# A change to a kernel

A Trainium2 kernel in raw Bass. Each change is traced through the code before it is run; then its result is given, and at the end why.

## The kernel

This version passes the check below. Parts that the changes do not touch are left out, as marked.

~~~python
from contextlib import ExitStack
import numpy as np
import concourse.bass as bass
from concourse import mybir
F32 = mybir.dt.float32
F32R = mybir.dt.float32r
BF16 = mybir.dt.bfloat16
I32 = mybir.dt.int32
ALU = mybir.AluOpType
ACT = mybir.ActivationFunctionType
AX = mybir.AxisListType.X
P = 128
B, T, D = 2, 512, 256
KD = D // P
HK, VR, DH = 16, 2, 128
C = 32
S = T // P
NT = B * S
BLK = (2 + VR) * DH
QKVZ = BLK + VR * DH
HC = VR * NT
W = HK * HC
FF = 1024
LN_EPS, L2_EPS, RMS_EPS = 1e-5, 1e-6, 1e-6
NEG_EG, EG, KDEC, BETA, EL = range(5)
KINDS = 5
HEADS, KVH, HD = 16, 4, 16
REP = HEADS // KVH
SLOT = 32
TT = B * T // P
QT = T // P
EXPERTS = 8
# ... lines 33 to 35 left out
class Signal:
    def __init__(self, nc, name, per=1, unit=1):
        self.sem, self.per, self.unit = nc.alloc_semaphore(name, num=min(nc.free_semaphores)), per, unit
    def __call__(self, i=None, k=0):
        return self.sem, self.unit * (k * self.per + (self.per if i is None else i + 1))
def signals(nc, table):
    return {name: Signal(nc, name, abs(per), 1 if per > 0 else 16) for name, per in table.items()}
# ... lines 43 to 50 left out
        self.engine, self.sig, self.n = engine, sig, 0
# ... lines 52 to 56 left out
def staged(nc, stage):
    return lambda n, shape, dt=F32: stage.enter_context(nc.sbuf_tensor(n, shape, dt))
# ... lines 59 to 61 left out
        at = next(stream, None)
# ... lines 63 to 68 left out
        at = next(stream, None)
        if at is not None:
            due.append((max(start + at, piece[0]), n, start, stream))
def build(nc, known, a, out):
    bank, pair = psum(nc)
    sb = lambda n, shape, dt=F32: nc.alloc_sbuf_tensor(n, shape, dt)
    dram = lambda n, shape: nc.dram_tensor(n, shape, F32, kind="Internal").ap()
    outer = ExitStack()
    m = {}
# ... lines 78 to 83 stand in the diff
    m["up_d"], m["down_d"] = dram("up_d", [P, KD, 2 * FF]), dram("down_d", [P, FF // P, D])
    m["up1_d"], m["down1_d"] = dram("up1_d", [P, KD, FF]), dram("down1_d", [P, FF // P, D])
    c = constants(nc)
    with ExitStack() as stage:
        gdn(nc, a, c, pair, bank, staged(nc, stage), dram, m)
    sb = staged(nc, outer)
    m["xn"], m["gates"], m["aon"] = sb("l1_xn", [P, TT, D]), sb("gsc", [P, TT, EXPERTS]), sb("aon", [P, TT, D])
    m["l1w2T"] = sb("l1w2T", [P, 8, D], F32R)
# ... lines 92 to 98 stand in the diff
        with ExitStack() as first:
            lm = staged(nc, first)
            t = layer1_in(nc, a, c, pair, bank, am, lm, m)
# ... lines 102 to 108 left out
PREP = {"px": -B, "pwba": -1, "psmall": -3, "pcw": -1, "cwp": 1, "cwe": 1, "iota": 2, "const": 15, "pln": 3 + NT, "prs": 1, "pxTp": NT, "pxT": NT, "pba": 1, "pgate": 9, "pact": 4, "pgsum": 1, "pgT": 1, "pgp": 5, "pg_d": -6}
# ... lines 110 to 117 left out
def prep(s, a, c, bank, m, wide, more, small, ints, rows):
    xa, xT, tab, half = m["yacc"], m["xT"], m["tab"], c["half"]
    bn, mv, rs = m["stats"]
    part, col, *t = [ints[:, i * P:(i + 1) * P].bitcast(I32) for i in range(8)]
    wba, xn = small[:, 0:128].rearrange("p (k n) -> p k n", k=KD), wide.rearrange("p (n d) -> p n d", n=NT)
# ... lines 123 to 129 left out
    def on_sync(sp):
        yield START["x"]
        for b in range(B):
            sp.dma_start(xa[:, b * S:(b + 1) * S, :], a["L0_attn_x"][b].rearrange("(q p) d -> p q d", p=P)).then_inc(s["px"].sem, 16)
# ... lines 134 to 140 left out
    def on_gpsimd(pool):
# ... lines 142 to 147 left out
        pool.tensor_tensor(rs[:, 0:NT], rs[:, 0:NT], c["neghalf"][:, 0:NT], ALU.pow).then_inc(s["prs"].sem, 1)
    def on_vector(v):
# ... lines 150 to 153 left out
        ch.step(v.tensor_tensor(c["ident"][:, :], part[:, :], col[:, :], ALU.is_equal))
        ch.step(v.tensor_copy(c["identb"][:, :], c["ident"][:, :]))
        ch.step(v.tensor_tensor(c["tri"][:, :], col[:, :], part[:, :], ALU.is_ge))
        ch.step(v.tensor_scalar(c["later"][:, :], c["tri"][:, :], 1.0, 1e30, ALU.subtract, ALU.mult))
# ... lines 158 to 160 left out
        for name in ("lo16",):
            low, high = t[4], t[3]
# ... lines 163 to 244 left out
        pe.matmul(bank[2][:, W:2 * W], c["ones"][:, :], g[:, :], start=True, stop=True).then_inc(s["pgsum"].sem, 1)
# ... lines 246 to 250 left out
    def on_scalar(act):
# ... lines 252 to 255 left out
        act.dma_start(alog[:, :], a["L0_attn_A_log"].partition_broadcast(P)).then_inc(s["psmall"].sem, 16)
# ... lines 257 to 267 left out
        act.activation(tm[:, :], tm[:, :], ACT.Exp, scale=-1.0).then_inc(s["pact"].sem, 1)
# ... lines 269 to 278 left out
    return {"sp": on_sync, "pool": on_gpsimd, "v": on_vector, "pe": on_tensor, "act": on_scalar}
TURN = 69.84
FSTEP = 7.32
# ... lines 282 to 322 left out
START = {
    "x": -358.07, "iota": -200.25, "small": -196.15, "const": -176.65, "q1in": 273.29, "q1out": 286.68, "fill": -63.99, "fill2": 35.07, "q0r": -108.49, "q0p": -40.98,
    "tb": -319.89, "px": -176.65, "prs": -200.25, "xn": -176.65, "xTp": -672.62, "xT": -24.66, "pba": 8.49, "abeta": -4.67, "ba": -39.9, "asp": -4.67, "sp1": -39.9, "asp2": -4.67,
    "sp2": -0.17, "pgs": -110.17, "gc": -0.17, "pgT": -110.17, "gp": -0.17, "atab": -4.67, "neg": -0.17, "g_d": -71.66, "qin": -373.76, "qin2": -104.04, "qc": -25.98, "qr": -7.16,
# ... lines 327 to 332 stand in the diff
        "proj": 8, "Ep": 4, "kTp": 2, "KK": 2, "qTp": 2, "QK": 2, "vTp": 4, "P16p": 1, "T16p": 1, "P32p": 1, "TU32p": 1, "P64p": 2, "U64p": 2,
        "zp": 4, "KSp": 6, "TR": 8, "SU": 6, "AV": 8, "oTp": 4, "wout": 4,
        "tap0": 8, "Y": 8, "Eexp": 4, "sqk": 2, "kt": 2, "sqq": 2, "P16": 1, "P32": 1, "T32": 1, "P64": 2, "U64": 2, "vn": 4, "z": 4, "QS": 6, "V2": 6, "V0": 8, "ssq": 4, "oT": 4,
# ... lines 336 to 343 stand in the diff
        return sb(n, shape, dt)
    rounded = lambda n, where, shape: nc.alloc_sbuf_tensor_at(n, shape, F32R, offset=base[where])
    many = lambda n, count, shape: [placed(f"{n}{i}", shape) for i in range(count)]
# ... lines 347 to 353 stand in the diff
    UB = many("UB", 2, [P, HC, P])
    sq, junk = placed("sq", [P, 2, 512]), sb("junk", [P, B, VR * DH])
    nk, nrm, ink, nq = (sb(n, [P, NT]) for n in ("nk", "nrm", "ink", "nq"))
    nqe, skd = many("nqe", 3, [P, NT]), many("skd", 3, [P, VR, NT])
    sk, nsk = sb("sk", [P, VR, NT]), sb("nsk", [P, VR, NT])
    blk, tb = sb("blk", [P, 272]), sb("tb", [P, 272])
# ... lines 360 to 377 left out
    wide = lambda b_: b_[:, :].rearrange("p (m i) -> p m i", i=2 * C)
    GR64, LAST = 64, HK - 1
    line = lambda t: t[tuple([slice(None)] * len(t.shape))].rearrange({3: "p a b -> p (a b)", 4: "p a b c -> p (a b c)", 2: "p a -> p a"}[len(t.shape)])
    gsum, gsc, gth = (sb("q" + n, [P, 6, 16], dt) for n, dt in (("sum", F32), ("scale", BF16), ("thr", F32)))
    s2, rt = sb("q_s2", [P, 6]), sb("f0_r", [P, TT])
    bits = int(np.float32(1e-8).view(np.uint32))
    least = float(np.uint32((bits + 0x7FFF + (bits >> 16 & 1)) & 0xFFFF0000).view(np.float32))
    raw = [line(t)[:, i * 1024:(i + 1) * 1024] for t in (A[1], vn[1], og) for i in range(2)]
    wb = [line(Yk[1]).bitcast(BF16)[:, i * 1024:(i + 1) * 1024] for i in range(2)] + [line(UB[1]).bitcast(BF16)[:, i * 1024:(i + 1) * 1024] for i in range(4)]
    tern, low = ([line(t).bitcast(BF16)[:, i * 1024:(i + 1) * 1024] for i in range(2)] for t in (kt[1], Yq[1]))
    magn, sign = ([line(t).bitcast(BF16)[:, i * 2048 + u * 1024:i * 2048 + (u + 1) * 1024] for t in (A[1], vn[1]) for i in range(2)] for u in range(2))
# ... lines 389 to 395 stand in the diff
    f0x = [[rounded(f"f0_x_{part}{b}", where, [P, KD, S, P]) for b, where in enumerate(homes)] for part, homes in (("hi", ("GL", "Tf")), ("lo", ("GR", "P4")))]
    down_r = [rounded(f"f0_down{i}", where, [P, 4, D]) for i, where in enumerate(("wv", "sq"))]
    low_r = [rounded(f"f0_low{i}", where, [P, 4, 512]) for i, where in enumerate(("E", "CM", "A0", "vn0"))]
    high_r = [rounded(f"f0_high_{where}", where, [P, n * 512]) for where, n in (("Yk0", 2), ("P2", 1), ("Ud", 1))]
    high = [line(t)[:, i * 512:(i + 1) * 512] for t, n in ((f0x[0][0], 2), (f0x[1][0], 2), (high_r[0], 2), (high_r[1], 1), (high_r[2], 1), (gate_r, 4), (up_r[0], 2), (up_r[1], 2)) for i in range(n)]
    rest = lambda n: low_r[n // 4][:, n % 4, :]
    hid = [line(t) for t in (E, CM, A[0], vn[0])]
    f0hs, f0sq = ([line(Yv)[:, (2 * i + u) * 512:(2 * i + u + 1) * 512] for u in range(2)] for i in range(2))
    f0acc = [t512[:, :], line(Td)]
# ... lines 405 to 408 left out
    at = lambda k: FIRST if k == 0 else FINAL if k == LAST else AT
    lane = lambda i: (i // 2, i % 2, (i % 2) * S + i // 2)
    both = lambda t, q: t[:, q:NT:S]
    pair3 = pair[1][:, :, :].rearrange("p b (q t) -> p (b q) t", t=P)
    def sp_rows(sp, k):
# ... lines 414 to 421 left out
    def sp_weights(sp, k):
# ... lines 423 to 439 left out
        if k:
            sp.wait_ge(*s["wo"](0, k - 1))
        sp.dma_start(wo[k % 2][:, :, :], Wo[:, k, :, :]).then_inc(s["wo"].sem, 16)
    def sp_blocks(sp, k):
# ... lines 444 to 505 left out
                ins = pe.transpose(bank[2 + half][:, u * P:(u + 1) * P], tiles(Y(t, k))[:, 4 * half + u, :], c["ident"][:, :])
# ... lines 507 to 548 left out
    def pe_inverse(pe, k):
        b2, b3 = bank[2], bank[3]
# ... lines 551 to 589 left out
        for j in range(8):
            low, up = lower(1, b2, j), upper(0, b3, j)
# ... lines 592 to 626 left out
                ins.then_inc(s["KSp"].sem, 1)
# ... lines 628 to 855 left out
    def v_key(v, k):
# ... lines 857 to 886 left out
    def v_query(v, k):
# ... lines 888 to 904 left out
    def v_value(v, k):
# ... lines 906 to 909 left out
    def v_inverse(v, k):
# ... lines 911 to 955 left out
        for lo, hi in (quarters[2:4], quarters[0:2]):
# ... lines 957 to 960 left out
    def v_recur(v, k):
# ... lines 962 to 982 left out
                    v.tensor_tensor(St[:, b, :, :], Sd[:, b, :, :], pS, ALU.add).then_inc(s["S"].sem, 1)
# ... lines 984 to 986 left out
                    v.tensor_copy(St[:, b, :, :], pS).then_inc(s["S"].sem, 1)
# ... lines 988 to 999 left out
    def v_finish(v, k):
# ... lines 1001 to 1009 left out
            v.scalar_tensor_tensor(ss[:, q, :, :], ss[:, q, :, :], 1.0 / DH, both(nqe[k % 3], q).unsqueeze(2).to_broadcast([P, B, VR]), ALU.mult, ALU.add).then_inc(s["ms"].sem, 1)
# ... lines 1011 to 1016 left out
    def pool_key(pool, k):
# ... lines 1018 to 1027 left out
    def pool_inverse(pool, k):
# ... lines 1029 to 1035 left out
    def pool_recur(pool, k):
# ... lines 1037 to 1049 left out
    def pool_finish(pool, k):
# ... lines 1051 to 1054 left out
            pool.tensor_tensor(rn[:, q, :, :], ss[:, q, :, :], c["neghalf"][:, 0:B * VR].rearrange("p (b h) -> p b h", b=B), ALU.pow).then_inc(s["rn"].sem, 1)
# ... lines 1056 to 1059 left out
    def sp_ternary(sp):
# ... lines 1061 to 1070 left out
    def v_units(v):
# ... lines 1072 to 1086 left out
    def v_ternary(v):
        ch = Chain(v, s["qthr"])
        for i in range(3):
# ... lines 1090 to 1096 left out
            for g in (2 * i, 2 * i + 1):
                yield START["qr"] + GROUPS[2 * i + 1] + 0.5 + 0.5 * (g % 2)
                v.tensor_tensor(in_groups(magn[g]), in_groups(magn[g]), over_group(gth, g), ALU.is_gt).then_inc(s["qcmp"].sem, 1)
    def pool_ternary(pool):
        ch = Chain(pool, s["qpool"])
        for g in range(6):
# ... lines 1103 to 1105 left out
            pool.wait_ge(*s["qcmp"](g))
# ... lines 1107 to 1117 left out
    def pe_turned_weights(pe):
        for g in range(6):
# ... lines 1120 to 1126 left out
            ins.then_inc(s["qtp"].sem, 1)
    def act_turned_weights(act):
        for g in range(6):
            yield START["qe"] + GROUPS[g]
            out = s["qout0" if g % 2 == 0 else "qout1"]
            act.wait_ge(*s["qtp"](g))
            if g >= 2:
                act.wait_ge(*out(g // 2 - 1))
            act.copy(turned[g % 2], bank[4 + g % 2].bitcast(BF16)).then_inc(s["qtc"].sem, 1)
# ... lines 1136 to 1140 left out
    def sp_second(sp):
        yield START["q1in"]
        sp.wait_ge(*s["TR"](7, LAST - 1))
        sp.dma_start(line(UB[0]).rearrange("p (t d) -> p t d", d=D), a["L1_ffn_w1"].rearrange("(t p) d -> p t d", p=P)).then_inc(s["qin1"].sem, 16)
        sp.wait_ge(*s["KSp"](5, LAST - 1))
        sp.wait_ge(*s["SU"](5, LAST - 1))
        for i in range(2):
            sp.dma_start(raw1[2 + i], a["L1_ffn_w2"][i * P:(i + 1) * P, :]).then_inc(s["qin2"].sem, 16)
# ... lines 1149 to 1154 stand in the diff
                yield START["r1"] + 2 * i + u
                if u == 0:
                    v.wait_ge(*s[f"qin{i + 1}"]())
                v.tensor_reduce(s2[:, 2 * i + u:2 * i + u + 1], raw1[2 * i + u], AX, ALU.add, apply_absolute_value=True).then_inc(s["abs1"].sem, 1)
# ... lines 1159 to 1161 left out
        v.tensor_reduce(s2[:, 4:6], total, AX, ALU.add).then_inc(s["thr1"].sem, 1)
        v.wait_ge(*s["thr1"](0))
        v.tensor_scalar(s2[:, 0:2], s2[:, 4:6], 1.0 / (FF * D), 0.7, ALU.mult, ALU.mult).then_inc(s["thr1"].sem, 1)
# ... lines 1165 to 1186 stand in the diff
            else:
# ... lines 1188 to 1201 stand in the diff
                act.dma_start(m["up1_d"][:, :, (g - 6) * 512:(g - 5) * 512], raw1[g - 6].rearrange("p (k f) -> p k f", k=KD)).then_inc(out.sem, 16)
            else:
                act.dma_start(m["down1_d"][:, :, (g - 8) * P:(g - 7) * P], raw1[g - 6].rearrange("p (f d) -> p f d", d=P)).then_inc(out.sem, 16)
    def sp_forward(sp):
# ... lines 1206 to 1208 left out
        sp.wait_ge(*s["proj"](3, LAST))
        sp.dma_start(gate_r[:, :, :].bitcast(F32), m["up_d"][:, :, 0:FF]).then_inc(s["f0wg"].sem, 16)
        sp.wait_ge(*s["KSp"](5, LAST - 2))
        sp.dma_start(up_r[0][:, :].bitcast(F32), m["up_d"][:, 0, FF:2 * FF]).then_inc(s["f0wu"].sem, 16)
        sp.wait_ge(*s["SU"](5, LAST - 2))
        sp.dma_start(up_r[1][:, :].bitcast(F32), m["up_d"][:, 1, FF:2 * FF]).then_inc(s["f0wu"].sem, 16)
        sp.wait_ge(*s["nqs"](0, LAST))
# ... lines 1216 to 1221 stand in the diff
            yield START["f0"] + FSTEP * n
            if n == 0:
                pe.wait_ge(*s["f0wg"]())
                pe.wait_ge(*s["f0wu"]())
                pe.wait_ge(*s["vn"](3, LAST))
            elif n == 1:
                pe.wait_ge(*s["U64"](1, LAST))
            else:
                pe.wait_ge(*s["f0h"](n - 2))
            if f == 0:
                pe.wait_ge(*s["f0xhi"](b))
                pe.wait_ge(*s["f0xlo"](b))
            for i in range(2):
                for d in range(KD):
                    for u in range(2):
                        ins = pe.matmul(pair[n % 2][:, i, :], up_f[2 * i + d][:, f * P:(f + 1) * P], f0x[u][b][:, d, :, :], start=(d + u == 0), stop=(d + u == KD))
# ... lines 1238 to 1250 stand in the diff
                    pe.wait_ge(*s["f0h"](14 + b))
                for f in range(8):
                    if t == 0:
                        pe.wait_ge(*s["f0rest"](8 * b + f))
                    for i, part in enumerate((high[8 * b + f], rest(8 * b + f))):
                        ins = pe.matmul(bank[2 * b + t // 2][:, t % 2 * D:(t % 2 + 1) * D], part[:, t * P:(t + 1) * P], down_r[f // 4][:, f % 4, :], start=(f + i == 0), stop=(f + i == 8))
                if t % 2:
                    ins.then_inc(s["f0dn"].sem, 1)
    def act_forward(act):
        for n in range(16):
            yield START["f0"] + FSTEP * (n + 1)
            act.wait_ge(*s["f0hid"](2 * n))
            if n == 0:
                act.wait_ge(*s["vTp"](3, LAST))
            elif n >= 2:
                act.wait_ge(*s["f0h"](n - 2))
            act.activation(f0hs[n % 2], pair[n % 2][:, 0, :], ACT.Silu).then_inc(s["f0act"].sem, 1)
            yield START["f0"] + FSTEP * (n + 1.7)
            act.wait_ge(*s["f0h"](n))
            if n == 0:
                act.wait_ge(*s["sub"](17, LAST))
            elif n == 8:
                act.wait_ge(*s["P32p"](0, LAST))
                act.wait_ge(*s["U16"](0, LAST))
            elif n % 8 > 2:
                act.wait_ge(*s["f0acc"](n - 3 - n // 8))
            elif n > 8:
                act.wait_ge(*s["f0acc"](6))
            act.activation(f0sq[n % 2] if n % 8 else f0acc[n // 8], hidden(n), ACT.Square).then_inc(s["f0sq"].sem, 1)
    part_time = lambda n: START["f0"] + FSTEP * (9.5 + .8 * n if n < 8 else 16.1 + (n - 8) / 16)
    def act_down_parts(act):
        for n in range(16):
            yield part_time(n)
            if n < 4 or n >= 8:
                act.wait_ge(*s["f0hid"](15 if n < 8 else 31))
            elif n < 6:
                act.wait_ge(*s["QK"](1, LAST))
            else:
                act.wait_ge(*s["TU32p"](0, LAST))
                act.wait_ge(*s["UBd"](0, LAST))
            act.wait_ge(*s["f0h"](n))
            act.copy(high[n], hidden(n)).then_inc(s["f0high"].sem, 1)
    def v_down_parts(v):
        for n in range(16):
            yield part_time(n) + 1.0
            v.wait_ge(*s["f0high"](n))
            v.wait_ge(*s["f0sq"](n))
            v.tensor_tensor(rest(n), hidden(n), high[n].bitcast(F32), ALU.subtract).then_inc(s["f0rest"].sem, 1)
    def pool_parts(pool):
        for b in range(B):
            yield START[f"f0x{b}"]
            if b == 0:
                pool.wait_ge(*s["Ep"](3, LAST))
            else:
                pool.wait_ge(*s["U64p"](1, LAST))
            hi, lo, x = f0x[0][b], f0x[1][b], xT[:, :, b * S:(b + 1) * S, :]
            pool.tensor_copy(hi[:, :, :, :], x).then_inc(s["f0xhi"].sem, 1)
            pool.wait_ge(*s["f0xhi"](b))
            yield START[f"f0x{b}"] + 2.0
            pool.tensor_tensor(lo[:, :, :, :], x, hi[:, :, :, :].bitcast(F32), ALU.subtract).then_inc(s["f0xlo"].sem, 1)
    def pool_forward(pool):
        for n in range(16):
            if n % 8:
                yield START["f0"] + FSTEP * (n + 2)
                pool.wait_ge(*s["f0sq"](n))
                if n % 8 > 1:
# ... lines 1317 to 1325 stand in the diff
            v.wait_ge(*s["f0act"](n))
            v.wait_ge(*s["f0hid"](2 * n + 1))
            if n == 4:
                v.wait_ge(*s["P64p"](1, LAST))
                v.wait_ge(*s["cm_out"](1, LAST))
            elif n == 8:
                v.wait_ge(*s["AV"](7, LAST - 1))
# ... lines 1333 to 1353 stand in the diff
        pool.memset(GL[:, :, :], 1.0).then_inc(s["zero"].sem, 1)
        pool.memset(GR[:, :, :], -1.0).then_inc(s["zero"].sem, 1)
# ... lines 1356 to 1358 left out
        pool.memset(UB[0][:, :, :], 0.0).then_inc(s["zero"].sem, 1)
        yield START["fill1"]
# ... lines 1361 to 1367 stand in the diff
        streams(pe, (pe_decays, pe_key, pe_query, pe_value, pe_inverse, pe_z, pe_recur, pe_finish), (start["pe"], pe_turned_weights), (pe_forward, pe_second))
    on_sync(nc.sync)
# ... lines 1370 to 1378 left out
def pe_turned(pe, s, tag, c, bank, src, t, dst_free):
    if t >= 2:
        pe.wait_ge(*s[dst_free](t - 2))
    for k in range(KD):
        ins = pe.transpose(bank[t % 2][:, k * P:(k + 1) * P], src[:, t, k * P:(k + 1) * P], c["ident"][:, :])
# ... lines 1384 to 1405 stand in the diff
    qkv = lambda i: pair[1 + i % 2]
    half = lambda i, k: qkv(i)[:, :, 0:QK * HD].rearrange("p t (h e two) -> p t h e two", e=HD // 2, two=2)[:, :, :, :, k]
# ... lines 1408 to 1438 stand in the diff
                if i == 0:
                    v.wait_ge(*s["cs"]())
# ... lines 1441 to 1448 left out
                v.tensor_tensor(qk[:, two(i), :, 1:HD:2], ro[2][:, :, :, :], ro[3][:, :, :, :], ALU.add).then_inc(s["rope"].sem, 1)
            for j in (i - 2, i - 1):
                n = 1 if j == i - 2 else 0
                if 0 <= j < QT:
                    v.wait_ge(*s["part"](part_at(j, n)))
                    v.tensor_tensor(flat[:, two(j), :], flat[:, two(j), :], parts[:, n, two(j), :], ALU.subtract).then_inc(s["sub"].sem, 1)
# ... lines 1455 to 1460 left out
        for i in range(4 * QT):
            t, g = divmod(i, KVH)
            v.wait_ge(*s["sc"](i))
            v.tensor_reduce(mx[:, t, g:g + 1], bank[i % 2][:, 0:(t + 1) * P], AX, ALU.max).then_inc(s["mx"].sem, 1)
    order = [(j, n) for i in range(QT + 2) for j, n in ((i - 2, 2), (i - 1, 1), (i, 0)) if 0 <= j < QT]
# ... lines 1466 to 1480 stand in the diff
            if i == 0:
                act.wait_ge(*s["slots"](0))
            if i < QT:
                act.wait_ge(*s["ro"](i))
                for u in range(2):
                    act.activation(vp[:, 2 * i + u, :, 0:HD], qkv(i)[:, u, QK * HD:QK * HD + KVH * HD].rearrange("p (g e) -> p g e", g=KVH),
                                   ACT.Copy, scale=r8[:, 2 * i + u:2 * i + u + 1]).then_inc(s["vp"].sem, 1)
            for j, n in ((i - 2, 2), (i - 1, 1), (i, 0)):
                if 0 <= j < QT:
                    if n == 0:
                        act.wait_ge(*s["rope"](j))
# ... lines 1492 to 1499 stand in the diff
        for n in range(10, 15):
            act_hidden(act, n)
        for u in range(2):
# ... lines 1503 to 1511 stand in the diff
        act.activation(h1[:, f, b * T:(b + 1) * T], bank[6 + n % 2][:, :], ACT.Gelu, bias=b1[:, f:f + 1]).then_inc(s["h1"].sem, 1)
    def pe_hidden(pe, n):
# ... lines 1514 to 1518 left out
        if n >= 2:
            pe.wait_ge(*s["h1"](n - 2))
        for i, x in enumerate(x_part):
            for k in range(KD):
# ... lines 1523 to 1530 stand in the diff
        for u in range(2):
            for k in range(KD):
                ins = pe.matmul(qkv(i)[:, u, 0:384], xT[:, k, 2 * i + u, :], wqkv[:, k, :], start=(k == 0), stop=(k == KD - 1))
            ins.then_inc(s["qkv"].sem, 1)
# ... lines 1535 to 1541 stand in the diff
        for n in range(7):
            pe_hidden(pe, n)
        pe_keys(pe, 0)
# ... lines 1545 to 1552 left out
        pe.wait_ge(*s["xTe"]())
# ... lines 1554 to 1572 left out
    def pe_first_max(pe, i):
# ... lines 1574 to 1576 left out
            pe.wait_ge(*s["qTe"](g // 2))
        if i >= 2:
            pe.wait_ge(*s["mx"](i - 2))
# ... lines 1580 to 1594 stand in the diff
        pool.tensor_tensor(r8[:, :], r8[:, :], c["neghalf"][:, 0:TT], ALU.pow).then_inc(s["r"].sem, 1)
        pool.wait_ge(*s["r"]())
        of_token = r8[:, :].unsqueeze(2).to_broadcast([P, TT, HD // 2])
        for w, wr in ((cos, csr), (sin, snr)):
# ... lines 1599 to 1601 left out
            ins.then_inc(s["cs"].sem, 1)
        pool.wait_ge(*s["xTe"]())
        for k in range(KD):
            pool.tensor_copy(x_part[0][:, k, :, :], xT[:, k, :, :]).then_inc(s["xhi"].sem, 1)
        for k in range(KD):
            pool.wait_ge(*s["xhi"](k))
            pool.tensor_tensor(x_part[1][:, k, :, :], xT[:, k, :, :], x_part[0][:, k, :, :].bitcast(F32), ALU.subtract).then_inc(s["xlo"].sem, 1)
        pool.wait_ge(*s["slots"](1))
        pool.memset(ks[:, :, :, USED:USED + 3], 1.0).then_inc(s["slots"].sem, 1)
        pool.memset(vp[:, :, :, HD:HD + 1], 1.0).then_inc(s["slots"].sem, 1)
# ... lines 1612 to 1614 left out
        pool.affine_select(out=by_query[:, :], in_=by_query[:, :], compare_op=ALU.is_ge, fill=-1e30, base=0, pattern=[[-1, P]], channel_multiplier=1).then_inc(s["masks"].sem, 1)
        pool.affine_select(out=by_key[:, :], in_=by_key[:, :], compare_op=ALU.is_ge, fill=-1e30, base=0, pattern=[[1, P]], channel_multiplier=-1).then_inc(s["masks"].sem, 1)
# ... lines 1617 to 1640 left out
def attention(nc, c, pair, bank, am, m, t_):
    N = B * REP
    s = signals(nc, {"qs": N - 2, "turn": 4 * N - 2, "turned": 4 * N - 2, "sc": 4 * QT, "mx": 4 * QT, "nm": 6, "e": 2 * QT, "ex": 2 * QT, "pv": QT, "oTe": 1, "oTt": 1, "rec": 1, "on": 1, "hhi": 1, "hlo": 1})
    h1, (h_hi, h_lo) = m["h1"], m["h1_part"]
    parts, qs0, kT, vp, by_query, by_key = (t_[n] for n in ("parts", "qs", "kT", "vp", "by_query", "by_key"))
    yacc, b2, aon = m["yacc"], m["b2"], m["aon"]
# ... lines 1647 to 1655 left out
    def pool_slots(pool, r):
        j, b = divmod(r, B)
        yield ATTN["slot"]
        if r >= 2:
            pool.wait_ge(*s["turn"](2 * second(r - 2) + 1))
# ... lines 1661 to 1670 left out
        ins.then_inc(s["turn"].sem, 1)
# ... lines 1672 to 1693 left out
            pe.matmul(top[i % 2][:, width - P:width], c["identb"][:, :], by_query[:, :], start=False, stop=True, skip_group_check=True).then_inc(s["sc"].sem, 1)
# ... lines 1695 to 1807 left out
def experts(nc, a, c, pair, bank, am, m, out):
    s = signals(nc, {"w13": -4, "w2": -1, "aot": TT, "aoe": TT, "wo": TT, "xm": TT, "y0": TT, "sq": TT, "ms": 1, "r": 1, "hx": TT, "mTt": TT, "mTe": TT, "gate": 1, "down1": QT, "y1": QT,
                     "gt": 15, "g3": 1, "bf": 2, "hid": 2 * B * EXPERTS, "act": B * EXPERTS, "h": B * EXPERTS, "part": 2 * B * EXPERTS, "sum": 4 * B * EXPERTS, "out": -B})
    xn, yacc, sc, aon, h1_part = m["xn"], m["yacc"], m["gates"], m["aon"], m["h1_part"]
    wo, gw, mn, w2T = (m[n] for n in ("l1_wo", "gw", "mn", "l1w2T"))
    hT, hx, r8, junk = am("l1_hT", [P, KD, TT, P]), am("hx", [P, TT, D]), am("r8m", [P, TT]), am("junk2", [P, D])
# ... lines 1814 to 1817 left out
    before = am("before", [P, EXPERTS, EXPERTS])
    NE = TT * EXPERTS
    over = lambda x: x[:, :].unsqueeze(2).to_broadcast([P, TT, EXPERTS])
# ... lines 1821 to 1825 left out
                sp.dma_start(w13[:, k, i, :, :], a["L1_attn_" + name][:, k * P:(k + 1) * P, :].rearrange("e p i -> p e i")).then_inc(s["w13"].sem, 16)
# ... lines 1827 to 1840 left out
        pool.tensor_tensor(r8[:, :], r8[:, :], c["neghalf"][:, 0:TT], ALU.pow).then_inc(s["r"].sem, 1)
# ... lines 1842 to 1877 left out
                ins.then_inc(s["wo"].sem, 1)
# ... lines 1879 to 1950 left out
        v.tensor_scalar(r8[:, :], r8[:, :], 1.0 / D, LN_EPS, ALU.mult, ALU.add).then_inc(s["ms"].sem, 1)
# ... lines 1952 to 2009 left out
~~~

## The check

Each version is built for the chip and then run in the instruction-level simulator with its race detector on. The run must end, and the outputs must be finite and agree with the reference within bounds. A version can fail by a data race, a semaphore race, a deadlock, NaN or inf, wrong values, a read of memory that it has not written, or a refusal by the build. The simulator fills memory that was never written with NaN and refuses most reads of bytes that still belong to an earlier tile.

## Change 1, to the kernel above

~~~diff
--- before.py
+++ after.py
@@ -78,6 +78,8 @@
     m["yacc"] = sb("yacc", [P, NT, D])
     m["xT"] = sb("xT", [P, KD, NT, P])
     m["tab"] = sb("tab", [P, HK, KINDS, VR, NT])
+    m["q_odd"] = sb("q_odd", [P, B, T])
+    m["an"], m["b1"] = sb("an", [P, KD]), sb("b1", [P, FF // P])
     m["nw"], m["cwall"] = sb("nw", [P, 1]), sb("cwall", [P, (2 + VR) * HK, 4])
     m["stats"] = sb("bn", [P, NT, 6]), sb("mv", [P, NT, 2]), sb("rs", [P, 16])
     m["g_d"] = nc.dram_tensor("g_d", [3, HK, HC * P], BF16, kind="Internal").ap()
@@ -92,7 +94,7 @@
     h1_at = nc.sbuf_base
     m["h1"] = sb("h1", [P, FF // P, B * T])
     m["h1_part"] = sb("h1_hi", [P, FF // P, B * T], F32R), nc.alloc_sbuf_tensor_at("h1_lo", [P, FF // P, B * T], F32R, offset=h1_at)
-    m["b1"], m["b2"] = sb("b1", [P, FF // P]), sb("b2", [P, D])
+    m["b2"] = sb("b2", [P, D])
     m["l1_wo"], m["gw"], m["mn"] = sb("l1_wo", [P, KD, D]), sb("gw", [P, KD, EXPERTS]), sb("mn", [P, KD])
     with ExitStack() as stage:
         am = staged(nc, stage)
@@ -327,6 +329,12 @@
     "qm": -26.73, "qg": -3.78, "q0m": -25.93, "q0g": -25.84, "qp": 14.71, "qt": 15.85, "qe": 34.55, "r1": 122.43, "q1s": 149.81, "q1t": 154.36, "q1c": 181.13, "q1p": 19.51,
     "q1tp": 187.62, "q1e": 661.37, "f0x0": 54.06, "f0x1": 63.06, "f0in": 253.76, "f0": 63.31, "f0y": 539.42, "fill1": 99.2, "cwp": -336.22, "cwe": -39.9,
 }
+SECOND = {"low": (169.5, 175.1, 176.9, 188.0), "turn": (185.0, 186.5, 188.6, 193.5), "keep": (186.0, 187.0, 188.0, 189.0), "load": 280.0, "scale": 160.0, "ms": (184.2, 187.0)}
+def later(m):
+    line = m["q_odd"][:, :, :].rearrange("p a b -> p (a b)")
+    wide = KD * (D + 2 * KVH * HD)
+    ropes = line[:, wide:wide + QT * HD].rearrange("p (w q e) -> p w q e", w=2, q=QT)
+    return line[:, 0:wide].rearrange("p (k n) -> p k n", k=KD), [ropes[:, w, :, :] for w in range(2)], m["an"], m["b1"]
 def gdn(nc, a, c, pair, bank, sb, dram, m):
     s = signals(nc, {
         "wqk": -2, "wv": -1, "wz": -1, "wo": -1, "gl": -2, "cm_out": -2, "blk": -8, "tu_out": -1, "base": -8,
@@ -336,8 +344,9 @@
         "tap": 24, "nks": 1, "norm": 4, "skd": 1, "nqs": 1, "nqe": 1, "CM": 2, "AT": 2, "sub": 18, "U0": 1, "T16": 1, "U16": 1, "U32": 1, "R": 6, "S": 6, "og": 8, "red": 4, "ms": 4, "y": 4,
         "nE": 2, "nrm": 1, "TU0": 1, "UBd": 1, "Tf": 1, "Sd": 4, "osz": 8, "rn": 4, "ogn": 4, "zero": 6, "tb0": 2,
         "qinA": -1, "qinB": -1, "qinC": -1, "qin1": -1, "qin2": -2, "qcast": 6, "qabs": 6, "qsign": 6, "qthr": 12, "qcmp": 10, "qpool": 24, "qlow": 4, "qtp": 10, "qtc": 10, "qout0": -5, "qout1": -5, "abs1": 4, "sum1": 1, "thr1": 3,
-        "f0wg": -1, "f0wu": -2, "f0w2": -2, "f0hid": 32, "f0xhi": 2, "f0xlo": 2, "f0act": 16, "f0h": 16, "f0sq": 16, "f0acc": 14, "f0ss": 1, "f0ms": 1, "f0r": 1, "f0dn": 4, "f0high": 16, "f0rest": 16, "f0y": 8} | PREP)
+        "f0wg": -1, "f0wu": -2, "f0w2": -2, "f0hid": 32, "f0xhi": 2, "f0xlo": 2, "f0act": 16, "f0h": 16, "f0sq": 16, "f0acc": 14, "f0ss": 2, "f0ms": 2, "f0r": 2, "l1w": -3, "l1an": -KD, "l1c": -2, "l1b": -FF // P, "wq": KD, "st": B, "ag": B, "va": B, "rs": 1, "f0dn": 4, "f0high": 16, "f0rest": 16, "f0y": 8} | PREP)
     tab, cw, xT, yacc = m["tab"], m["cwall"], m["xT"], m["yacc"]
+    bn, mv, rs = m["stats"]
     base = {}
     def placed(n, shape, dt=F32):
         base[n] = nc.sbuf_base
@@ -347,7 +356,7 @@
     wqk, wv = placed("wqk", [P, 2, KD, BLK]), placed("wv", [P, KD, BLK])
     wz, wo = sb("wz", [P, KD, VR * DH]), many("wo", 2, [P, VR, D])
     GL, GR = placed("GL", [6, HC, P], BF16), placed("GR", [6, HC, P], BF16)
-    Yk, Yq, Yv = many("Yk", 3, [P, B, T]), many("Yq", 2, [P, B, T]), sb("Yv", [P, VR, B, T])
+    Yk, Yq, Yv = many("Yk", 3, [P, B, T]), [placed("Yq0", [P, B, T]), m["q_odd"]], sb("Yv", [P, VR, B, T])
     kt, vn = many("kt", 3, [P, NT, DH]), many("vn", 2, [P, NT, VR, DH])
     E, CM, A = placed("E", [P, VR, NT, P]), placed("CM", [P, VR, NT, P]), many("A", 2, [P, VR, NT, P])
     Td, Ud, P2, Tf, P4 = (placed(n, [P, HC, w]) for n, w in (("Td", C), ("Ud", C), ("P2", C), ("Tf", 2 * C), ("P4", 2 * C)))
@@ -389,7 +398,9 @@
     magn, sign = magn + tern, sign + low
     turned = [line(Yk[2]), line(kt[2])]
     raw1 = [line(UB[0])[:, i * 1024:(i + 1) * 1024] for i in range(2)] + [line(Yk[2]), line(kt[2])]
-    tern1, low1 = (line(Yq[0]).bitcast(BF16)[:, i * 1024:(i + 1) * 1024] for i in range(2))
+    low1 = [line(Yq[0]).bitcast(BF16)[:, i * 1024:(i + 1) * 1024] for i in range(2)]
+    tern1 = [line(UB[1]).bitcast(BF16)[:, i * 1024:(i + 1) * 1024] for i in range(4)]
+    wqkv, ropes, an, b1 = later(m)
     gate_r = rounded("f0_gate", "wqk", [P, KD, FF])
     up_r = [rounded(f"f0_up{d}", where, [P, FF]) for d, where in enumerate(("Yk1", "kt1"))]
     up_f = [gate_r[:, k, :] for k in range(KD)] + [t[:, :] for t in up_r]
@@ -1149,6 +1160,26 @@
         yield START["q1out"]
         sp.wait_ge(*s["qout0"]())
         sp.wait_ge(*s["qout1"]())
+    def sp_ahead(sp):
+        yield SECOND["load"]
+        sp.wait_ge(*s["KSp"](5, LAST))
+        for name, c0, c1 in (("w_q", 0, D), ("w_k", D, D + KVH * HD), ("w_v", D + KVH * HD, D + 2 * KVH * HD)):
+            sp.dma_start(wqkv[:, :, c0:c1], a["L1_attn_" + name].rearrange("(k p) n -> p k n", p=P)).then_inc(s["l1w"].sem, 16)
+        for k in range(KD):
+            sp.dma_start(an[:, k:k + 1], a["L1_attn_attn_norm_w"][k * P:(k + 1) * P].rearrange("(p o) -> p o", o=1)).then_inc(s["l1an"].sem, 16)
+        for table, name in zip(ropes, ("rope_cos", "rope_sin")):
+            sp.dma_start(table, a[name].rearrange("(q p) e -> p q e", p=P)).then_inc(s["l1c"].sem, 16)
+        for f in range(FF // P):
+            sp.dma_start(b1[:, f:f + 1], a["L1_ffn_b1"][f * P:(f + 1) * P].rearrange("(p o) -> p o", o=1)).then_inc(s["l1b"].sem, 16)
+        sp.wait_ge(*s["l1c"]())
+        sp.wait_ge(*s["l1b"]())
+    def pool_ahead(pool):
+        for k in range(KD):
+            yield START["f0"] + FSTEP * (17.5 + k)
+            if k == 0:
+                pool.wait_ge(*s["l1w"]())
+                pool.wait_ge(*s["l1an"]())
+            pool.tensor_scalar(wqkv[:, k, :], wqkv[:, k, :], an[:, k:k + 1], None, ALU.mult).then_inc(s["wq"].sem, 1)
     def v_second(v):
         for i in range(2):
             for u in range(2):
@@ -1165,22 +1196,20 @@
         v.wait_ge(*s["thr1"](1))
         v.tensor_scalar(s2[:, 2:4], s2[:, 0:2], -1.0, None, ALU.mult).then_inc(s["thr1"].sem, 1)
         for g in range(6, 10):
-            i = (g - 6) // 2
-            yield START["q1c"] + 4.0 * (g - 6)
-            v.wait_ge(*(s["qcmp"](g - 1) if g > 6 else s["thr1"](2)))
-            v.tensor_scalar(low1, raw1[g - 6], s2[:, 2 + i:3 + i], None, ALU.is_le).then_inc(s["qlow"].sem, 1)
-            yield START["q1c"] + 4.0 * (g - 6) + 1.0
+            i, lo, out = (g - 6) // 2, low1[g % 2], tern1[g - 6]
+            yield SECOND["low"][g - 6]
+            v.wait_ge(*(s["qcmp"](g - 2) if g > 7 else s["thr1"](2)))
+            v.tensor_scalar(lo, raw1[g - 6], s2[:, 2 + i:3 + i], None, ALU.is_le).then_inc(s["qlow"].sem, 1)
+            yield SECOND["low"][g - 6] + 0.1
             v.wait_ge(*s["qlow"](g - 6))
-            if g > 6:
-                v.wait_ge(*s["qtp"](g - 1))
-            v.scalar_tensor_tensor(tern1, raw1[g - 6], s2[:, i:i + 1], low1, ALU.is_ge, ALU.subtract).then_inc(s["qcmp"].sem, 1)
+            v.scalar_tensor_tensor(out, raw1[g - 6], s2[:, i:i + 1], lo, ALU.is_ge, ALU.subtract).then_inc(s["qcmp"].sem, 1)
     def pe_second(pe):
         yield START["q1s"]
         pe.wait_ge(*s["abs1"]())
         pe.wait_ge(*s["V0"](7, LAST))
         pe.matmul(bank[6][:, 0:4], c["ones"][:, :], s2[:, 0:4], start=True, stop=True).then_inc(s["sum1"].sem, 1)
         for g in range(6, 10):
-            yield START["q1tp"] + 4.0 * (g - 6)
+            yield SECOND["turn"][g - 6]
             pe.wait_ge(*s["qcmp"](g))
             if g < 8:
                 pe.wait_ge(*s["og"](6 + g % 2, LAST))
@@ -1188,14 +1217,14 @@
                 pe.wait_ge(*s["qtc"](g - 2))
             for u in range(8):
                 at = (u % 4 * 2 + u // 4) if g < 8 else u
-                ins = pe.transpose(bank[4 + g % 2].bitcast(BF16)[:, u * P:(u + 1) * P], tern1[:, at * P:(at + 1) * P], c["identb"][:, :])
+                ins = pe.transpose(bank[4 + g % 2].bitcast(BF16)[:, u * P:(u + 1) * P], tern1[g - 6][:, at * P:(at + 1) * P], c["identb"][:, :])
             ins.then_inc(s["qtp"].sem, 1)
     def act_second(act):
         for g in range(6, 10):
-            yield START["q1e"] + 4.0 * (g - 6)
+            yield SECOND["keep"][g - 6]
             out = s["qout0" if g % 2 == 0 else "qout1"]
             act.wait_ge(*s["qtp"](g))
-            act.wait_ge(*out(g // 2 - 1))
+            act.wait_ge(*out(2))
             act.copy(raw1[g - 6], bank[4 + g % 2].bitcast(BF16)).then_inc(s["qtc"].sem, 1)
             act.wait_ge(*s["qtc"](g))
             if g < 8:
@@ -1216,6 +1245,7 @@
         sp.dma_start(down_r[1][:, :, :].bitcast(F32), m["down_d"][:, 4:8, :]).then_inc(s["f0w2"].sem, 16)
         sp.wait_ge(*s["proj"](7, LAST))
         sp.dma_start(down_r[0][:, :, :].bitcast(F32), m["down_d"][:, 0:4, :]).then_inc(s["f0w2"].sem, 16)
+    sums_at = lambda b: bank[6][:, 8 + b * QT:8 + (b + 1) * QT]
     def pe_forward(pe):
         for n in range(16):
             b, f = divmod(n, 8)
@@ -1238,13 +1268,13 @@
                 ins.then_inc(s["f0hid"].sem, 1)
         pe.wait_ge(*s["f0w2"]())
         for b in range(B):
-            if b:
-                yield START["f0"] + FSTEP * 17
-                pe.wait_ge(*s["f0acc"]())
-                for t in range(TT):
-                    ins = pe.matmul(bank[2][:, t:t + 1], f0acc[t // QT][:, t % QT * P:(t % QT + 1) * P], c["ones"][:, 0:1], start=True, stop=True)
-                ins.then_inc(s["f0ss"].sem, 1)
-                pe.wait_ge(*s["f0ms"]())
+            yield START["f0"] + FSTEP * (16.4 if b == 0 else 17)
+            pe.wait_ge(*s["f0acc"](6 + 7 * b))
+            if b == 0:
+                pe.wait_ge(*s["thr1"](0))
+            for t in range(QT):
+                ins = pe.matmul(sums_at(b)[:, t:t + 1], f0acc[b][:, t * P:(t + 1) * P], c["ones"][:, 0:1], start=True, stop=True)
+            ins.then_inc(s["f0ss"].sem, 1)
             for t in range(QT):
                 yield START["f0"] + FSTEP * (16.5 + b + t / 5)
                 if t == 0:
@@ -1317,9 +1347,12 @@
                     pool.wait_ge(*s["f0acc"](n - 2 - n // 8))
                 acc = f0acc[n // 8]
                 pool.tensor_tensor(acc, acc, f0sq[n % 2], ALU.add).then_inc(s["f0acc"].sem, 1)
-        yield START["f0"] + FSTEP * 18
-        pool.wait_ge(*s["f0ms"]())
-        pool.tensor_tensor(rt[:, :], rt[:, :], c["neghalf"][:, 0:TT], ALU.pow).then_inc(s["f0r"].sem, 1)
+        for b in range(B):
+            yield START["f0"] + FSTEP * (17 + 2 * b)
+            pool.wait_ge(*s["f0ms"](b))
+            pool.tensor_tensor(rt[:, b * QT:(b + 1) * QT], rt[:, b * QT:(b + 1) * QT], c["neghalf"][:, 0:QT], ALU.pow).then_inc(s["f0r"].sem, 1)
+        pool.wait_ge(*s["va"](0))
+        pool.tensor_tensor(rs[:, 0:QT], rs[:, 0:QT], c["neghalf"][:, 0:QT], ALU.pow).then_inc(s["rs"].sem, 1)
     def v_forward(v):
         for n in range(16):
             yield START["f0"] + FSTEP * (n + 1.3)
@@ -1333,21 +1366,35 @@
             elif n == 12:
                 v.wait_ge(*s["TR"](1, LAST - 1))
             v.tensor_tensor(hidden(n), f0hs[n % 2], pair[n % 2][:, 1, :], ALU.mult).then_inc(s["f0h"].sem, 1)
-        yield START["f0"] + FSTEP * 17
-        v.wait_ge(*s["f0ss"]())
-        v.tensor_scalar(rt[:, :], bank[2][:, 0:TT], 1.0 / FF, float(np.finfo(np.float32).eps), ALU.mult, ALU.add).then_inc(s["f0ms"].sem, 1)
         yield START["f0y"]
-        v.wait_ge(*s["f0r"]())
         v.wait_ge(*s["y"](3, LAST))
-        for t in range(TT):
-            v.wait_ge(*s["f0dn"](t // 2))
-            v.scalar_tensor_tensor(yacc[:, t, :], bank[t // 2][:, t % 2 * D:(t % 2 + 1) * D], rt[:, t:t + 1], yacc[:, t, :], ALU.mult, ALU.add).then_inc(s["f0y"].sem, 1)
+        for b in range(B):
+            v.wait_ge(*s["f0r"](b))
+            for i in range(2):
+                v.wait_ge(*s["f0dn"](2 * b + i))
+                for t in (b * QT + 2 * i, b * QT + 2 * i + 1):
+                    v.scalar_tensor_tensor(yacc[:, t, :], bank[t // 2][:, t % 2 * D:(t % 2 + 1) * D], rt[:, t:t + 1], yacc[:, t, :], ALU.mult, ALU.add).then_inc(s["f0y"].sem, 1)
+                v.wait_ge(*s["f0y"](b * QT + 2 * i + 1))
+                for t in (b * QT + 2 * i, b * QT + 2 * i + 1):
+                    ins = v.bn_stats(bn[:, t, :], yacc[:, t, :])
+            ins.then_inc(s["st"].sem, 1)
+            v.wait_ge(*s["st"](b))
+            for t in range(b * QT, (b + 1) * QT):
+                ins = v.bn_aggr(mv[:, t, :], bn[:, t, :])
+            ins.then_inc(s["ag"].sem, 1)
+            v.wait_ge(*s["ag"](b))
+            v.tensor_scalar(rs[:, b * QT:(b + 1) * QT], mv[:, b * QT:(b + 1) * QT, 1], LN_EPS, None, ALU.add).then_inc(s["va"].sem, 1)
+    def v_factors(v):
+        for b in range(B):
+            yield SECOND["ms"][b]
+            v.wait_ge(*s["f0ss"](b))
+            v.tensor_scalar(rt[:, b * QT:(b + 1) * QT], sums_at(b), 1.0 / FF, float(np.finfo(np.float32).eps), ALU.mult, ALU.add).then_inc(s["f0ms"].sem, 1)
     def streams(engine, kinds, first, last):
         in_order([(TURN * k, f(engine, k)) for k in range(HK) for f in kinds] + [(0.0, f(engine)) for f in first] + [(TURN * LAST, f(engine)) for f in last])
     def on_sync(sp):
-        streams(sp, (sp_rows, sp_weights, sp_blocks), (start["sp"], sp_ternary), (sp_forward, sp_second))
+        streams(sp, (sp_rows, sp_weights, sp_blocks), (start["sp"], sp_ternary), (sp_forward, sp_second, sp_ahead))
     def on_vector(v):
-        streams(v, (v_key, v_query, v_value, v_inverse, v_recur, v_finish), (start["v"], v_units, v_ternary), (v_forward, v_down_parts, v_second))
+        streams(v, (v_key, v_query, v_value, v_inverse, v_recur, v_finish), (start["v"], v_units, v_ternary), (v_forward, v_down_parts, v_factors, v_second))
     def pool_fill(pool):
         yield START["fill"]
         pool.wait_ge(*s["pln"]())
@@ -1361,7 +1408,7 @@
         pool.wait_ge(*s["qtp"](5))
         pool.memset(UB[1][:, :, :], 0.0).then_inc(s["zero"].sem, 1)
     def on_gpsimd(pool):
-        streams(pool, (pool_key, pool_inverse, pool_recur, pool_finish), (start["pool"], pool_fill, pool_ternary), (pool_parts, pool_forward))
+        streams(pool, (pool_key, pool_inverse, pool_recur, pool_finish), (start["pool"], pool_fill, pool_ternary), (pool_parts, pool_forward, pool_ahead))
     def on_scalar(act):
         streams(act, (act_decays, act_key, act_query, act_value, act_inverse, act_z, act_recur, act_finish), (start["act"], act_cast, act_magnitude, act_sign, act_turned_weights), (act_forward, act_down_parts, act_second))
     def on_tensor(pe):
@@ -1384,22 +1431,21 @@
     ins.then_inc(s[tag].sem, 1)
 QK = HEADS + KVH
 def layer1_in(nc, a, c, pair, bank, am, lm, m):
-    s = signals(nc, {"l1w": -3, "l1an": -KD, "l1s": -5, "l1b": -FF // P, "l1wo": -1, "l1gw": -1, "st": 1, "ag": 1, "va": 1, "rs": 1, "x": TT, "ms": 2, "r": 1, "cs": 3, "wq": KD,
+    s = signals(nc, {"l1s": -1 - KD, "l1wo": -1, "l1gw": -1, "rs": 1, "x": TT, "ms": 2, "r": 1, "cs": 3,
                      "xTt": TT, "xTe": TT, "qkv": TT, "ro": QT, "vp": TT, "rope": QT, "xhi": KD, "xlo": KD, "part": 3 * QT, "sub": 2 * QT, "slots": 5, "masks": 4, "ks": QT,
                      "kTt": 4, "kTa": 2, "kTe": 2, "sc": 4 * QT, "mx": 4 * QT, "slot": 2, "qTt": 2, "qTe": 2, "f1w": -2, "hid": 16, "h1": 16})
     xa, xn, xT = m["yacc"], m["xn"], m["xT"]
     bn, mv, rs = m["stats"]
-    h1, w2T, b1, b2, wo, gw, mn = (m[n] for n in ("h1", "l1w2T", "b1", "b2", "l1_wo", "gw", "mn"))
+    h1, w2T, b2, wo, gw, mn = (m[n] for n in ("h1", "l1w2T", "b2", "l1_wo", "gw", "mn"))
+    wqkv, (cos, sin), an, b1 = later(m)
     parts, vp, qs = am("qk_parts", [P, 3, TT, QK * HD], BF16), am("vp", [P, TT, KVH, SLOT]), am("qs", [P, TT, KVH, P], BF16)
     kT, qT = am("kT", [P, KVH, TT, P], BF16), am("qTm0", [P, KVH, QT, P], BF16)
     mx = am("mx0", [P, QT, KVH])
     seats = lambda b, part: parts[:, part, b * QT:(b + 1) * QT, 0:D].rearrange("p t (g j e) -> p t g j e", g=KVH, j=REP)[:, :, :, 0, :]
     by_query, by_key = am("by_query", [P, P], BF16), am("by_key", [P, P], BF16)
     w1T, x_part = lm("l1w1T", [P, KD, FF], F32R), [lm(f"x_{n}", [P, KD, TT, P], F32R) for n in ("hi", "lo")]
-    wqkv = lm("wqkv", [P, KD, D + 2 * KVH * HD])
-    cos, sin = lm("cos", [P, QT, HD // 2]), lm("sin", [P, QT, HD // 2])
     csr, snr = lm("cos_r", [P, TT, HD // 2]), lm("sin_r", [P, TT, HD // 2])
-    an, r8 = lm("an", [P, KD]), lm("r8", [P, TT])
+    r8 = lm("r8", [P, TT])
     qk, ks = lm("qk", [P, TT, QK, HD]), lm("ks", [P, TT, KVH, P], BF16)
     ro = [lm(f"ro{i}", [P, 2, QK, HD // 2]) for i in range(4)]
     two = lambda i: slice(2 * i, 2 * i + 2)
@@ -1408,31 +1454,26 @@
     turns = lambda w, i: w[:, two(i), :].unsqueeze(2).to_broadcast([P, 2, QK, HD // 2])
     flat = qk[:, :, :, :].rearrange("p t h e -> p t (h e)")
     def on_sync(sp):
-        for name, c0, c1 in (("w_q", 0, D), ("w_k", D, D + KVH * HD), ("w_v", D + KVH * HD, D + 2 * KVH * HD)):
-            sp.dma_start(wqkv[:, :, c0:c1], a["L1_attn_" + name].rearrange("(k p) n -> p k n", p=P)).then_inc(s["l1w"].sem, 16)
         sp.dma_start(w1T[:, :, :].bitcast(F32), m["up1_d"]).then_inc(s["f1w"].sem, 16)
         sp.dma_start(w2T[:, :, :].bitcast(F32), m["down1_d"]).then_inc(s["f1w"].sem, 16)
-        for f in range(FF // P):
-            sp.dma_start(b1[:, f:f + 1], a["L1_ffn_b1"][f * P:(f + 1) * P].rearrange("(p o) -> p o", o=1)).then_inc(s["l1b"].sem, 16)
+        for k in range(KD):
+            sp.dma_start(mn[:, k:k + 1], a["L1_attn_moe_norm_w"][k * P:(k + 1) * P].rearrange("(p o) -> p o", o=1)).then_inc(s["l1s"].sem, 16)
+        sp.dma_start(b2[:, :], a["L1_ffn_b2"].partition_broadcast(P)).then_inc(s["l1s"].sem, 16)
+        sp.dma_start(gw[:, :, :], a["L1_attn_gate_w"].rearrange("(k p) n -> p k n", p=P)).then_inc(s["l1gw"].sem, 16)
+        sp.dma_start(wo[:, :, :], a["L1_attn_w_o"].rearrange("(k p) n -> p k n", p=P)).then_inc(s["l1wo"].sem, 16)
+        sp.wait_ge(*s["l1s"]())
         sp.wait_ge(*s["l1wo"]())
         sp.wait_ge(*s["l1gw"]())
-        sp.wait_ge(*s["l1b"]())
     def on_vector(v):
         for t in range(TT):
-            ins = v.bn_stats(bn[:, t, :], xa[:, t, :])
-        ins.then_inc(s["st"].sem, 1)
-        v.wait_ge(*s["st"]())
-        for t in range(TT):
-            ins = v.bn_aggr(mv[:, t, :], bn[:, t, :])
-        ins.then_inc(s["ag"].sem, 1)
-        v.wait_ge(*s["ag"]())
-        v.tensor_scalar(rs[:, 0:TT], mv[:, :, 1], LN_EPS, None, ALU.add).then_inc(s["va"].sem, 1)
-        v.wait_ge(*s["rs"]())
-        for t in range(TT):
+            if t == QT:
+                v.wait_ge(*s["rs"]())
             v.tensor_scalar(xn[:, t, :], xa[:, t, :], mv[:, t, 0:1], rs[:, t:t + 1], ALU.subtract, ALU.mult).then_inc(s["x"].sem, 1)
-        v.tensor_tensor(r8[:, :], mv[:, :, 1], rs[:, 0:TT], ALU.mult).then_inc(s["ms"].sem, 1)
-        v.wait_ge(*s["ms"](0))
-        v.tensor_tensor(r8[:, :], r8[:, :], rs[:, 0:TT], ALU.mult).then_inc(s["ms"].sem, 1)
+            if t == QT:
+                v.tensor_tensor(r8[:, :], mv[:, :, 1], rs[:, 0:TT], ALU.mult).then_inc(s["ms"].sem, 1)
+            elif t == QT + 1:
+                v.wait_ge(*s["ms"](0))
+                v.tensor_tensor(r8[:, :], r8[:, :], rs[:, 0:TT], ALU.mult).then_inc(s["ms"].sem, 1)
         for i in range(QT + 2):
             if i < QT:
                 v.wait_ge(*s["qkv"](2 * i + 1))
@@ -1466,15 +1507,6 @@
     part_at = lambda j, n: order.index((j, n))
     subs = [(j, n) for i in range(QT + 2) for j, n in ((i - 2, 1), (i - 1, 0)) if 0 <= j < QT]
     def on_scalar(act):
-        for t, name, landed in ((an, "attn_norm_w", s["l1an"]), (mn, "moe_norm_w", s["l1s"])):
-            for k in range(KD):
-                act.dma_start(t[:, k:k + 1], a["L1_attn_" + name][k * P:(k + 1) * P].rearrange("(p o) -> p o", o=1)).then_inc(landed.sem, 16)
-            if t is an:
-                act.dma_start(cos[:, :, :], a["rope_cos"].rearrange("(q p) e -> p q e", p=P)).then_inc(s["l1s"].sem, 16)
-                act.dma_start(sin[:, :, :], a["rope_sin"].rearrange("(q p) e -> p q e", p=P)).then_inc(s["l1s"].sem, 16)
-        act.dma_start(b2[:, :], a["L1_ffn_b2"].partition_broadcast(P)).then_inc(s["l1s"].sem, 16)
-        act.dma_start(gw[:, :, :], a["L1_attn_gate_w"].rearrange("(k p) n -> p k n", p=P)).then_inc(s["l1gw"].sem, 16)
-        act.dma_start(wo[:, :, :], a["L1_attn_w_o"].rearrange("(k p) n -> p k n", p=P)).then_inc(s["l1wo"].sem, 16)
         for t in range(TT):
             act_turned_x(act, t)
         for i in range(QT + 2):
@@ -1492,8 +1524,6 @@
                     else:
                         act.wait_ge(*s["sub"](subs.index((j, n - 1))))
                     act.copy(parts[:, n, two(j), :], flat[:, two(j), :]).then_inc(s["part"].sem, 1)
-            if i == 1:
-                act.wait_ge(*s["l1b"]())
             if i >= 1:
                 for n in range(2):
                     act_hidden(act, 2 * (i - 1) + n)
@@ -1503,9 +1533,10 @@
             act.wait_ge(*s["kTt"](2 + u))
             act.copy(kT[:, 2 * u:2 * u + 2, QT:TT, :], bank[2 + u].bitcast(BF16).rearrange("p (g t i) -> p g t i", g=2, t=QT)).then_inc(s["kTa"].sem, 1)
         act_hidden(act, 15)
+    over = lambda t: bank[(0, 1, 6, 7)[t % 4]]
     def act_turned_x(act, t):
         act.wait_ge(*s["xTt"](t))
-        act.copy(xT[:, :, t, :], bank[t % 2][:, 0:D].rearrange("p (k t) -> p k t", k=KD)).then_inc(s["xTe"].sem, 1)
+        act.copy(xT[:, :, t, :], over(t)[:, 0:D].rearrange("p (k t) -> p k t", k=KD)).then_inc(s["xTe"].sem, 1)
     def act_hidden(act, n):
         b, f = divmod(n, 8)
         act.wait_ge(*s["hid"](n))
@@ -1523,8 +1554,6 @@
                 ins = pe.matmul(bank[6 + n % 2][:, :], w1T[:, k, f * P:(f + 1) * P], x[:, k, b * QT:(b + 1) * QT, :], start=(i + k == 0), stop=(i + k == KD))
         ins.then_inc(s["hid"].sem, 1)
     def pe_qkv(pe, i):
-        if i == 0:
-            pe.wait_ge(*s["wq"]())
         pe.wait_ge(*s["xTe"](2 * i + 1))
         if i >= 2:
             pe.wait_ge(*s["vp"](2 * (i - 2) + 1))
@@ -1535,7 +1564,11 @@
     def on_tensor(pe):
         for t in range(TT):
             pe.wait_ge(*s["x"](t))
-            pe_turned(pe, s, "xTt", c, bank, xn, t, "xTe")
+            if t >= 4:
+                pe.wait_ge(*s["xTe"](t - 4))
+            for k in range(KD):
+                ins = pe.transpose(over(t)[:, k * P:(k + 1) * P], xn[:, t, k * P:(k + 1) * P], c["ident"][:, :])
+            ins.then_inc(s["xTt"].sem, 1)
             if t % 2 and t >= 3:
                 pe_qkv(pe, t // 2 - 1)
         pe_qkv(pe, QT - 1)
@@ -1580,15 +1613,9 @@
         pe.matmul(bank[i % 2][:, 0:width], qT[0:USED, g, t, :], kT[0:USED, g, 0:t + 1, :], start=True, stop=False, skip_group_check=True)
         pe.matmul(bank[i % 2][:, width - P:width], c["identb"][:, :], by_query[:, :], start=False, stop=True, skip_group_check=True).then_inc(s["sc"].sem, 1)
     def on_gpsimd(pool):
+        pool.tensor_tensor(rs[:, QT:TT], rs[:, QT:TT], c["neghalf"][:, QT:TT], ALU.pow).then_inc(s["rs"].sem, 1)
         pool.memset(vp[:, :, :, :], 0.0).then_inc(s["slots"].sem, 1)
-        pool.wait_ge(*s["va"]())
-        pool.tensor_tensor(rs[:, 0:TT], rs[:, 0:TT], c["neghalf"][:, 0:TT], ALU.pow).then_inc(s["rs"].sem, 1)
-        pool.wait_ge(*s["l1w"]())
-        pool.wait_ge(*s["l1an"]())
-        for k in range(KD):
-            pool.tensor_scalar(wqkv[:, k, :], wqkv[:, k, :], an[:, k:k + 1], None, ALU.mult).then_inc(s["wq"].sem, 1)
         pool.memset(ks[:, :, :, USED:P], 0.0).then_inc(s["slots"].sem, 1)
-        pool.wait_ge(*s["l1s"]())
         pool.wait_ge(*s["ms"](1))
         pool.tensor_scalar(r8[:, :], r8[:, :], LN_EPS, None, ALU.add).then_inc(s["cs"].sem, 1)
         pool.wait_ge(*s["cs"](0))
~~~

### Trace

1. Hunks in order.
 - `m["q_odd"]` [P,2,512], `an` and `b1` become long-lived; `b1` leaves its old line.
 - `SECOND` times and `later(m)` are added, the latter viewing `q_odd` as `wqkv` and two rope tables.
 - Semaphores: `f0ss`, `f0ms`, `f0r` go from 1 to 2; `l1w`, `l1an`, `l1c`, `l1b`, `wq`, `st`, `ag`, `va`, `rs` enter `gdn`.
 - `Yq[1]` becomes `q_odd`. `low1` is two halves of `Yq[0]`; `tern1` is four quarters of `UB[1]`.
 - `sp_ahead` and `pool_ahead` are new.
 - The `v_second`, `pe_second`, `act_second` loops are retimed, `v_second` and `act_second` with new waits.
 - Sums of squares move from bank 2 to `bank[6]` columns 8:16, in two batches.
 - Pool's `pow`, `v_forward`'s tail (norm statistics) and `v_factors` are split by batch.
 - `layer1_in`: loads and statistics removed, transposes over banks 0, 1, 6, 7, `rs` in two halves.

2. Does `later` fit? `wide` = 2·(256+128) = 768 and the ropes take 2·4·8 = 64, so 832 of 1024 floats are used. `low1`: 2·1024 bf16 in 1024 floats. `tern1`: `UB` has 16·128 = 2048 floats, or 4·1024 bf16. All fit. The net growth in layer 1 is about 4096−3072−256 bytes.

3. Is `q_odd` free when `sp_ahead` writes it? Head 15 uses `Yq[1]`. The DMA waits `s["KSp"](5, LAST)`. Query transposes of head 15 precede that in data flow; other readers' lines are left out, and no printed reader follows it.

4. Does Pool see the loaded weights? `pool_ahead` waits for all of `l1w` (48) and `l1an` (32). SP waits `l1c` (32) and `l1b` (128) before leaving `gdn`. The lines joining the stages are left out, but the old code read `yacc` at the start of layer 1 with no wait, so the stage boundary likely carries `rs`, `wqkv` and ropes across too. Pool is at 191.4 and SP's load at 280, but these are sort keys per queue; SP's load needs only head 15's `KSp`, which nothing in `pool_ahead` holds up. No cycle.

5. `tern1` in `UB[1]`: is head 15 finished with it? V's g=6 write follows `thr1(2)`, which follows `sum1`, issued on PE after `V0(7, LAST)`. The loading of `UB[0]` waits `TR(7, LAST - 1)`, so TR is the last reader of UB, and `V0` has the same count of eight. The V0 lines are left out; the printed chain gives no conflict.

6. `low1` reuse: g=8 waits `qcmp(6)` and g=9 waits `qcmp(7)`, the readers of the same half. g=6 and g=7 use different halves. Each quarter of `tern1` is written once.

7. `act.wait_ge(*out(2))` for g=8: value 48, already met by g=6's wait on the same queue, so the later DMA's increments cannot substitute for it. `raw1[2]` is no source of the g=6 DMA, which reads `raw1[0]`. SP waits the full 80 at the end. Closed.

8. Queue cycle around the sums? PE keys: sums b=0 at 63.31+7.32·16.4 = 183.36; down t=0..3 at 184.1 to 188.5; sums b=1 have key 187.75 but their generator reaches them after 188.5. Turns g=6, 7 at 185.0 and 186.5 come before; g=8 at 188.6 after. V keys: `f0h(15)` 182.6, `v_factors` 184.2 and 187.0, low g=9 at 188.0. V at 187.0 waits for `f0ss(1)`, which needs `f0acc(13)`, from `f0sq(15)` (ACT 185.55) and `f0h(15)`. `f0sq(15)` and `f0h(15)` are issued earlier, and nothing in the chain waits for V's entry at 187.0. No deadlock.

9. Bank 6 accesses. PE b=0 writes columns 8:12 after `thr1(0)`, which orders the columns 0:4 sum read before it. V reads `sums_at(0)`, columns 8:12, after `f0ss(0)`. PE b=1 then writes columns 12:16 of the same bank, with `pe.wait_ge(*s["f0acc"](13))` as its only wait. Is V's read finished by then? The removed code had `pe.wait_ge(*s["f0ms"]())`; the new PE code has no wait on `f0ms`.

10. Test for a transitive order. `f0acc(13)` is Pool's add for n=15, behind `f0sq(15)` on ACT and `f0h(15)` on V. V issues `f0h(15)` at 182.6, before the factor read at 184.2, so it says nothing of that read. PE's other waits in between: `f0rest(0..7)` (V key at most 174.8), `f0h(14)`, `qcmp(6)` and `qcmp(7)` (V keys 169.6 and 175.2). All precede 184.2 on V. `f0rest(13..15)`, which follow the read, are waited only after the b=1 sums. Pool's wait `f0ms(0)` comes after its n=15 add. No printed line orders V's read before PE's write.

11. The bytes are disjoint, but the Trainium skill's PSUM page says a TensorE write and a VectorE read in the same bank and quadrant collide even at different columns, and that guarding must go by bank. All 128 partitions are shared. The b=0 wait on `thr1(0)`, for disjoint columns 0:4, guards at exactly that granularity.

12. Rest of the sums: bank `t // 2` of the down product is read after `f0dn(2b+i)`, raised per bank, so that is ordered. `f0y(...)`, `st`, `ag` separate each statistic from its reader.

13. Layer 1: `over(t)` reuse waits `xTe(t-4)`. Banks 6 and 7 are later written by `pe_hidden`, whose x parts follow Pool's wait for all `xTe`. V's t=4 waits `rs`; `ms` still runs after it. `l1s` is 3 DMAs, and SP waits 48.

14. Forecast: values and progress look sound. The one opening is V's read of `sums_at(0)` against PE's b=1 write in bank 6. It is unordered, though far apart in time, so a checker of orderings by bank would report it while one by bytes would not. A data race is the likelier result.

Verdict before the run: it fails with a data race (chance of passing: 42 in 100).

### Result

The version failed with a data race.

~~~text
PsumBankConflict: PSUM bank conflict (core 0): PE WRITE(banks3) and the earlier DVE READ(banks3) both use PSUM bank 6, partitions 0-31, and nothing orders them: the earlier instruction is DVE instruction #1767 and engine PE is only synchronized with DVE instructions through #1763.
Prior Instruction I-4849 : DVE TensorScalarPtr wait:S[f0ss]>=1 out=[dt.float32@f0_r_set:[[8, 128], [1, 4]]] in=[dt.float32@banks3_set+8:[[1024, 128], [1, 4]], 0.0009765625, 0.00000011920928955078125] op0=AluOpType.mult reverse0=False op1=AluOpType.add reverse1=False apply_transpose=False is_tensor_scalar_addr=False is_scalar_tensor_tensor=False is_tensor_tensor_scan=False negate_second_output=False  update:S[f0ms]++1
Current Instruction I-18412 :  PE Matmult wait:S[f0acc]>=14 out=[dt.float32@banks3_set+12:[[1024, 128], [1, 1]]] in=[dt.float32@c_ones_set:[[128, 128], [1, 1]], dt.float32@Td_set:[[512, 128], [1, 128]]] start_tensor_calc=True stop_tensor_calc=True tile_size=(128, 128) tile_position=(0, 0) 
~~~

## Trying a fix

Steps 9 to 11 found this fault. DVE I-4849 reads `banks3_set+8`, raising `f0ms`; PE I-18412 writes `banks3_set+12` after only `f0acc` >= 14, both in bank 6. The repair can supply `f0ms(0)` before PE's second batch of sums.

~~~diff
--- before.py
+++ after.py
@@ -1271,6 +1271,5 @@
             yield START["f0"] + FSTEP * (16.4 if b == 0 else 17)
             pe.wait_ge(*s["f0acc"](6 + 7 * b))
-            if b == 0:
-                pe.wait_ge(*s["thr1"](0))
+            pe.wait_ge(*(s["f0ms"](0) if b else s["thr1"](0)))
             for t in range(QT):
                 ins = pe.matmul(sums_at(b)[:, t:t + 1], f0acc[b][:, t * P:(t + 1) * P], c["ones"][:, 0:1], start=True, stop=True)
~~~

PE now writes columns 12:16 only after V has finished reading columns 8:12, so the bank 6 pair is ordered. The new wait needs only `f0ss(0)`, already raised by PE, and V's factor entry at 184.2, ahead of the entry at 187.0 that waits for `f0ss(1)`; no cycle shows. The count needed is one of two. The remaining risk is a second fault in the large change that this conflict hid, perhaps at the stage boundary. Chance of passing: 80 in 100.

The patched version passed the check.

The run confirms that the ordering now satisfies the check and that the added wait causes no deadlock; the patched version was not run on a chip. The patch cures the fault: `f0ms(0)` is raised by the very read that PE must not overlap. It gives up only the overlap of PE's second batch of sums with V's first factor read, and keeps the split into batches.

## Why change 1 failed

The rule that decides is order by bank, not by byte. It is in the message and in the Trainium skill's PSUM page, which reports that TensorE writes collide with VectorE reads of one bank and quadrant at disjoint columns too.

Before the change, all sums went to `bank[2]` in one batch, and `pe.wait_ge(*s["f0ms"]())` kept PE off it until V had read.

On a chip, any overlap of the two would raise `PSUM_COLLISION` and could corrupt the read; whether they meet in time is not run.

The trace in hindsight. Steps 9 to 11 decided it, and they hold. The `f0rest` keys in step 10 also hold when recounted: at most 174.8 for n up to 7, and past 184.2 from n=13. Step 10's list of PE's waits between the two batches omits `og(6, LAST)` and `og(7, LAST)`, which the turns of g=6 and g=7 wait for and whose raising lines are left out. The message settles them: PE is synchronized with DVE only through #1763, and the read is #1767.

Steps 3 and 5 rested on left-out readers of `q_odd` and `UB[1]`, and step 4 on left-out stage joins. "Far apart in time" in step 14 is a guess. The simulator pass of the patched version shows no failure there from the doubts in steps 3 to 5.

To carry over. When a PSUM result is split into batches that share a bank and a quadrant, check that each later TensorE write is ordered after the VectorE read of the earlier batch, by a wait or by a chain of waits, even at disjoint columns. Look first at what a removed wait on the reader's semaphore used to order.
